# A change to a kernel

A Trainium2 kernel in raw Bass. Each change is traced through the code before it is run; then its result is given, and at the end why.

## The inputs

From the reference program:

~~~python
kernel_name = 'mk_dlrm_tower_d1_rec_r8_b3b4ac'
~~~

The reference program's inputs, by name, type and shape:

~~~text
dense_ctx: float32 [512, 16]
ids: int32 [512, 40]
tbl_0: float32 [1000, 32]
tbl_1: float32 [125000, 32]
tbl_2: float32 [1250, 32]
tbl_3: float32 [1000, 32]
tbl_4: float32 [12500, 32]
tbl_5: float32 [1000, 32]
tbl_6: float32 [125000, 32]
tbl_7: float32 [12500, 32]
tbl_8: float32 [1250, 32]
tbl_9: float32 [125000, 32]
tbl_10: float32 [1250, 32]
tbl_11: float32 [1250, 32]
tbl_12: float32 [1250, 32]
tbl_13: float32 [1000, 32]
tbl_14: float32 [1000, 32]
tbl_15: float32 [12500, 32]
tbl_16: float32 [1250, 32]
tbl_17: float32 [1250, 32]
tbl_18: float32 [1250, 32]
tbl_19: float32 [1250, 32]
tbl_20: float32 [1250, 32]
tbl_21: float32 [12500, 32]
tbl_22: float32 [1250, 32]
tbl_23: float32 [12500, 32]
tbl_24: float32 [1250, 32]
tbl_25: float32 [1000, 32]
tbl_26: float32 [1250, 32]
tbl_27: float32 [1000, 32]
tbl_28: float32 [12500, 32]
tbl_29: float32 [1250, 32]
tbl_30: float32 [125000, 32]
tbl_31: float32 [125000, 32]
tbl_32: float32 [12500, 32]
tbl_33: float32 [1250, 32]
tbl_34: float32 [1250, 32]
tbl_35: float32 [1000, 32]
tbl_36: float32 [1250, 32]
tbl_37: float32 [1000, 32]
tbl_38: float32 [12500, 32]
tbl_39: float32 [1250, 32]
W_top1: float32 [32, 512]
b_top1: float32 [512]
W_top2: float32 [512, 256]
b_top2: float32 [256]
W_top3: float32 [256, 1]
L0_rec_W: float32 [780, 32, 32]
L0_rec_dense_w: float32 [780, 16]
L0_rec_dense_b: float32 [16]
L0_rec_gamma: float32 [16]
L0_rec_beta: float32 [16]
~~~

## The kernel

This version passes the check below.

~~~python
import numpy as np
import concourse.bass as bass
from concourse import mybir
from contextlib import ExitStack
B, F, E, D = 512, 40, 32, 16
CTX = 16
N1, N2 = 512, 256
LN_EPS = 0.001
P = 128
BT = B // P
R = P // E
G = F // R
ROWS_OF = [sum(range(1, j + 1)) for j in range(G)]
NBR = G * (G + 1) // 2
def build(nc, ids, tables, w_nat, w_dense, dense_b, gamma, beta, ctx_in, w1, b1, w2, b2, w3,
          ident_in, sel_in, out):
    fp32, i32 = mybir.dt.float32, mybir.dt.int32
    ALU, ACT, AX = mybir.AluOpType, mybir.ActivationFunctionType, mybir.AxisListType
    with ExitStack() as ctx:
        def sb(name, shape, dt=fp32):
            return ctx.enter_context(nc.sbuf_tensor(name, shape, dt))
        def pb(name, shape, dt=fp32):
            return ctx.enter_context(nc.psum_tensor(name, shape, dt))
        def sem(name):
            return ctx.enter_context(nc.semaphore(name))
        ids_sb = sb("ids_sb", [P, F, BT], i32)
        emb = sb("emb", [P, 2, BT, R, E])
        xT = sb("xT", [P, G, B])
        w_sb = sb("w_sb", [P, 2, G, P])
        wd_sb = sb("wd_sb", [P, NBR * R, D])
        prod = sb("prod", [P, 3, R, B])
        ident = sb("ident", [P, P])
        sel = sb("sel", [P, D])
        hT = sb("hT", [P, B])
        ones = sb("ones", [1, P])
        db_sb = sb("db_sb", [1, D])
        gcol = sb("gcol", [D + CTX, 1])
        bcol = sb("bcol", [D + CTX, 1])
        w1_sb = sb("w1_sb", [D + CTX, N1])
        b1_sb = sb("b1_sb", [P, N1 // P])
        w2_sb = sb("w2_sb", [P, N1 // P, N2])
        b2_sb = sb("b2_sb", [P, N2 // P])
        w3_sb = sb("w3_sb", [P, N2 // P])
        h_sb = sb("h_sb", [P, BT, D])
        sq = sb("sq", [P, BT, D])
        stat = sb("stat", [P, 4, BT])
        eps = sb("eps", [P, 1])
        warm = sb("warm", [P, 1])
        cat = sb("cat", [P, BT, D + CTX])
        catT = sb("catT", [D + CTX, B])
        a1 = sb("a1", [P, N1 // P, B])
        a2 = sb("a2", [P, N2 // P, B])
        y_sb = sb("y_sb", [1, B])
        t_ps = [pb(f"t_ps{i}", [P, 2, B]) for i in range(2)]
        hT_ps = pb("hT_ps", [P, B])
        x_ps = pb("x_ps", [P, B])
        m_ps = [pb(f"m_ps{i}", [P, B]) for i in range(2)]
        ids_in = sem("ids_in")
        gathered = [sem(f"gathered{j}") for j in range(G)]
        w_in = [sem(f"w_in{i}") for i in range(2)]
        consts_in = sem("consts_in")
        memset_done = sem("memset_done")
        x_turned = sem("x_turned")
        x_kept = sem("x_kept")
        t_ready = sem("t_ready")
        prod_ready = sem("prod_ready")
        summed = sem("summed")
        top_in = sem("top_in")
        h_copied = sem("h_copied")
        hb_ready = sem("hb_ready")
        ln = sem("ln")
        std_ready = sem("std_ready")
        cat_ready = sem("cat_ready")
        cat_turned = sem("cat_turned")
        catT_ready = sem("catT_ready")
        l1_ready = sem("l1_ready")
        a1_ready = sem("a1_ready")
        l2_ready = sem("l2_ready")
        a2_ready = sem("a2_ready")
        y_ready = sem("y_ready")
        y_kept = sem("y_kept")
        stored = sem("stored")
        block = ctx.enter_context(nc.Block())
        steps = [(J, I) for J in range(G) for I in range(J + 1)]
        width = {s: R if s[1] < s[0] else R - 1 for s in steps}
        NH = 2 * len(steps)
        @block.sync
        def _(sp):
            sp.dma_start(ids_sb[:], ids).then_inc(ids_in, 16)
            sp.dma_start(ident[:], ident_in).then_inc(consts_in, 16)
            for j in range(R):
                sp.dma_start(wd_sb[j * E:(j + 1) * E].rearrange("p k d -> p (k d)"),
                             w_dense[j:j + 1, :].to_broadcast([E, NBR * R * D])).then_inc(consts_in, 16)
            for J in range(G):
                if J >= 2:
                    sp.wait_ge(t_ready, 2 * ROWS_OF[J - 1])
                sp.dma_start(w_sb[:, J % 2, 0:J + 1, :],
                             w_nat[:, ROWS_OF[J] * P:(ROWS_OF[J] + J + 1) * P]
                             .rearrange("p (i c) -> p i c", c=P)).then_inc(w_in[J % 2], 16)
                if J == 1:
                    sp.wait_ge(memset_done, 1)
                    for dst, src in ((sel[:], sel_in), (db_sb[:], dense_b), (gcol[0:D], gamma),
                                     (bcol[0:D], beta), (w1_sb[:], w1), (b1_sb[:], b1),
                                     (w2_sb[:], w2.rearrange("(k p) n -> p k n", p=P)), (b2_sb[:], b2),
                                     (w3_sb[:], w3),
                                     (cat[:, :, D:], ctx_in.rearrange("(t p) c -> p t c", p=P))):
                        sp.dma_start(dst, src).then_inc(top_in, 16)
            sp.wait_ge(y_kept, 1)
            sp.dma_start(out, y_sb[:]).then_inc(stored, 16)
            sp.wait_ge(stored, 16)
        CONSTS1 = 16 * (1 + R)
        CONSTS = 16 * 10
        @block.gpsimd
        def _(pool):
            pool.wait_ge(ids_in, 16)
            for J in range(G):
                if J >= 2:
                    pool.wait_ge(x_turned, J - 1)
                for t in range(BT):
                    for r in range(R):
                        f = J * R + r
                        pool.indirect_dma_start(
                            emb[:, J % 2, t, r, :], None, tables[f],
                            bass.IndirectOffsetOnAxis(ap=ids_sb[:, f, t:t + 1], axis=0),
                        ).then_inc(gathered[J], 16)
        @block.scalar
        def _(act):
            act.wait_ge(memset_done, 1)
            act.activation(warm[:], eps[:], ACT.Sqrt)
            for J in range(G):
                act.wait_ge(x_turned, J + 1)
                act.activation(xT[:, J, :], x_ps[:], ACT.Copy).then_inc(x_kept, 1)
            act.wait_ge(summed, len(steps))
            for c in range(2):
                act.activation(hT[c * E:c * E + D, :], hT_ps[c * E:c * E + D, :], ACT.Copy).then_inc(h_copied, 1)
            act.wait_ge(ln, 4)
            act.activation(stat[:, 2, :], stat[:, 1, :], ACT.Sqrt, bias=eps[:], scale=1.0 / D).then_inc(std_ready, 1)
            act.wait_ge(cat_turned, 1)
            act.wait_ge(top_in, CONSTS)
            act.activation(catT[:], x_ps[0:D + CTX, :], ACT.Identity, bias=bcol[:], scale=gcol[:]).then_inc(catT_ready, 1)
            for c in range(N1 // P):
                act.wait_ge(l1_ready, c + 1)
                act.activation(a1[:, c, :], m_ps[c % 2][:], ACT.Relu, bias=b1_sb[:, c:c + 1]).then_inc(a1_ready, 1)
            for c in range(N2 // P):
                act.wait_ge(l2_ready, c + 1)
                act.activation(a2[:, c, :], m_ps[c % 2][:], ACT.Relu, bias=b2_sb[:, c:c + 1]).then_inc(a2_ready, 1)
            act.wait_ge(y_ready, 1)
            act.activation(y_sb[:], x_ps[0:1, :], ACT.Copy).then_inc(y_kept, 1)
        @block.vector
        def _(dve):
            dve.memset(hT[:], 0.0)
            dve.memset(ones[:], 1.0)
            dve.memset(gcol[:], 1.0)
            dve.memset(bcol[:], 0.0)
            dve.memset(eps[:], LN_EPS).then_inc(memset_done, 1)
            h = 0
            for s, (J, I) in enumerate(steps):
                for half in range(2):
                    n = min(2, width[J, I] - 2 * half)
                    dve.wait_ge(t_ready, h + 1)
                    if half == 0 and I == 0:
                        dve.wait_ge(x_kept, J + 1)
                    if half == 0 and s >= 3:
                        dve.wait_ge(summed, s - 2)
                    dve.tensor_tensor(
                        prod[:, s % 3, 2 * half:2 * half + n, :], t_ps[h % 2][:, 0:n, :],
                        xT[:, J:J + 1, :].to_broadcast([P, n, B]), ALU.mult).then_inc(prod_ready, 1)
                    h += 1
            dve.wait_ge(summed, len(steps))
            for c in range(2, R):
                dve.tensor_copy(hT[c * E:c * E + D, :], hT_ps[c * E:c * E + D, :]).then_inc(h_copied, 1)
            dve.wait_ge(hb_ready, 1)
            hb = m_ps[0][:, 0:BT * D].rearrange("p (t d) -> p t d", d=D)
            dve.tensor_reduce(stat[:, 0, :], hb, AX.X, ALU.add).then_inc(ln, 1)
            dve.wait_ge(ln, 1)
            dve.tensor_scalar(stat[:, 3, :], stat[:, 0, :], 1.0 / D, None, ALU.mult).then_inc(ln, 1)
            dve.wait_ge(ln, 2)
            dve.tensor_tensor(h_sb[:], hb, stat[:, 3, :].unsqueeze(2).to_broadcast([P, BT, D]), ALU.subtract).then_inc(ln, 1)
            dve.wait_ge(ln, 3)
            dve.tensor_tensor(sq[:], h_sb[:], h_sb[:], ALU.mult).then_inc(cat_ready, 1)
            dve.wait_ge(cat_ready, 1)
            dve.tensor_reduce(stat[:, 1, :], sq[:], AX.X, ALU.add).then_inc(ln, 1)
            dve.wait_ge(std_ready, 1)
            dve.reciprocal(stat[:, 0, :], stat[:, 2, :]).then_inc(ln, 1)
            dve.wait_ge(ln, 5)
            dve.tensor_tensor(cat[:, :, 0:D], h_sb[:], stat[:, 0, :].unsqueeze(2).to_broadcast([P, BT, D]), ALU.mult).then_inc(cat_ready, 1)
        @block.tensor
        def _(pe):
            h = 0
            opened = set()
            def reduce_step(s):
                J, I = steps[s]
                pe.wait_ge(prod_ready, 2 * (s + 1))
                for q in range(width[J, I]):
                    final = (s == len(steps) - 1) if q < R - 1 else (s == len(steps) - 2)
                    last = pe.matmul(hT_ps[q * E:q * E + D, :], wd_sb[:, s * R + q, :], prod[:, s % 3, q, :],
                                     start=q not in opened, stop=final)
                    opened.add(q)
                last.then_inc(summed, 1)
            pe.wait_ge(consts_in, CONSTS1)
            for s, (J, I) in enumerate(steps):
                if I == 0:
                    pe.wait_ge(gathered[J], 16 * R * BT)
                    if J >= 1:
                        pe.wait_ge(x_kept, J)
                    for t in range(BT):
                        last = pe.transpose(x_ps[:, t * P:(t + 1) * P],
                                            emb[:, J % 2, t, :, :].rearrange("p r e -> p (r e)"), ident[:])
                    last.then_inc(x_turned, 1)
                    pe.wait_ge(x_kept, J + 1)
                    pe.wait_ge(w_in[J % 2], 16 * (J // 2 + 1))
                for half in range(2):
                    n = min(2, width[J, I] - 2 * half)
                    if h >= 2:
                        pe.wait_ge(prod_ready, h - 1)
                    for k in range(n):
                        q = 2 * half + k
                        last = pe.matmul(t_ps[h % 2][:, k, :], w_sb[q * E:(q + 1) * E, J % 2, I, :],
                                         xT[q * E:(q + 1) * E, I, :], start=True, stop=True)
                    last.then_inc(t_ready, 1)
                    h += 1
                if s >= 1:
                    reduce_step(s - 1)
            reduce_step(len(steps) - 1)
            pe.wait_ge(h_copied, R)
            pe.wait_ge(top_in, CONSTS)
            for t in range(BT):
                o = m_ps[0][:, t * D:(t + 1) * D]
                pe.matmul(o, hT[:, t * P:(t + 1) * P], sel[:], start=True, stop=False)
                last = pe.matmul(o, ones[:], db_sb[:], start=False, stop=True)
            last.then_inc(hb_ready, 1)
            pe.wait_ge(cat_ready, 2)
            for t in range(BT):
                last = pe.transpose(x_ps[0:D + CTX, t * P:(t + 1) * P], cat[:, t, :], ident[:])
            last.then_inc(cat_turned, 1)
            pe.wait_ge(catT_ready, 1)
            for c in range(N1 // P):
                if c >= 2:
                    pe.wait_ge(a1_ready, c - 1)
                pe.matmul(m_ps[c % 2][:], w1_sb[:, c * P:(c + 1) * P], catT[:], start=True, stop=True).then_inc(l1_ready, 1)
            pe.wait_ge(a1_ready, N1 // P)
            for c in range(N2 // P):
                for k in range(N1 // P):
                    last = pe.matmul(m_ps[c % 2][:], w2_sb[:, k, c * P:(c + 1) * P], a1[:, k, :],
                                     start=k == 0, stop=k == N1 // P - 1)
                last.then_inc(l2_ready, 1)
            for k in range(N2 // P):
                pe.wait_ge(a2_ready, k + 1)
                last = pe.matmul(x_ps[0:1, :], w3_sb[:, k:k + 1], a2[:, k, :], start=k == 0, stop=k == N2 // P - 1)
            last.then_inc(y_ready, 1)
def kernel(**inputs):
    import concourse.bacc as bacc
    from concourse.bass_utils import run_bass_kernel_spmd
    a = {k: np.ascontiguousarray(v) for k, v in inputs.items()}
    arrays = {}
    arrays["ids"] = np.ascontiguousarray(a["ids"].reshape(BT, P, F).transpose(1, 2, 0).astype(np.int32, copy=False))
    for f in range(F):
        arrays[f"tbl_{f}"] = a[f"tbl_{f}"]
    pair = np.full((F, F), -1)
    pair[np.triu_indices(F, 1)] = np.arange(F * (F - 1) // 2)
    w_nat = np.zeros((R, E, NBR, R, E), a["L0_rec_W"].dtype)
    w_dense = np.zeros((R, NBR, R, D), a["L0_rec_dense_w"].dtype)
    for J in range(G):
        for I in range(J + 1):
            for q in range(R):
                for r in range(R):
                    p = pair[I * R + q, J * R + r]
                    if p >= 0:
                        w_nat[q, :, ROWS_OF[J] + I, r, :] = a["L0_rec_W"][p]
                        w_dense[r, ROWS_OF[J] + I, q, :] = a["L0_rec_dense_w"][p]
    arrays["w_nat"] = w_nat.reshape(P, NBR * P)
    arrays["w_dense"] = w_dense.reshape(R, NBR * R * D)
    arrays["dense_b"] = a["L0_rec_dense_b"].reshape(1, D)
    arrays["gamma"] = a["L0_rec_gamma"].reshape(D, 1)
    arrays["beta"] = a["L0_rec_beta"].reshape(D, 1)
    arrays["ctx_in"] = a["dense_ctx"]
    arrays["w1"] = a["W_top1"]
    arrays["b1"] = np.ascontiguousarray(a["b_top1"].reshape(N1 // P, P).T)
    arrays["w2"] = a["W_top2"]
    arrays["b2"] = np.ascontiguousarray(a["b_top2"].reshape(N2 // P, P).T)
    arrays["w3"] = np.ascontiguousarray(a["W_top3"].reshape(N2 // P, P).T)
    arrays["ident_in"] = np.eye(P, dtype=np.float32)
    arrays["sel_in"] = np.concatenate([np.eye(E, D, dtype=np.float32)] * R, axis=0)
    nc = bacc.Bacc("TRN2", target_bir_lowering=False, num_devices=1)
    ap = {n: nc.dram_tensor(n, v.shape, mybir.dt.from_np(v.dtype), kind="ExternalInput").ap() for n, v in arrays.items()}
    out = nc.dram_tensor("out", (B, 1), mybir.dt.float32, kind="ExternalOutput").ap()
    tables = [ap.pop(f"tbl_{f}") for f in range(F)]
    build(nc, tables=tables, out=out.rearrange("b o -> o b"), **ap)
    r = run_bass_kernel_spmd(nc, [arrays], core_ids=[0])
    return r.results[0]["out"]
~~~

## The check

Each version is built for the chip and then run in the instruction-level simulator with its race detector on. The run must end, and the outputs must be finite and agree with the reference within bounds. A version can fail by a data race, a semaphore race, a deadlock, NaN or inf, wrong values, a read of memory that it has not written, or a refusal by the build. The simulator fills memory that was never written with NaN and refuses most reads of bytes that still belong to an earlier tile. The race detector takes semaphore waits and drains, with what follows from them, as order. Queue order serves between TensorE's matmuls and transposes, except in the row-tile case below; on another engine it does not order a compute instruction's write after an earlier compute instruction's read, whatever the distance. It also counts as data races, when nothing orders them, two engines on one PSUM bank and 32-partition quadrant, reads included; two matmuls from different row tiles of one tiling mode into one bank and quadrant; and two Pool instructions in which different Q7 cores both read or both write the same 16 partitions, the cores being counted from each operand's start partition. A wait on an engine's compute instruction covers its earlier compute instructions. Most reads of SBUF or PSUM bytes last written under another tensor's name are refused, padding included.

## Change 1, to the kernel above

~~~diff
--- before.py
+++ after.py
@@ -12,9 +12,15 @@
 G = F // R
 ROWS_OF = [sum(range(1, j + 1)) for j in range(G)]
 NBR = G * (G + 1) // 2
+HALVES = 2
+BH = B // HALVES
+TH = BH // P
+CR = 5
+NC = NBR // CR
+HIGH_BITS = 0xFFFFF000
 def build(nc, ids, tables, w_nat, w_dense, dense_b, gamma, beta, ctx_in, w1, b1, w2, b2, w3,
-          ident_in, sel_in, out):
-    fp32, i32 = mybir.dt.float32, mybir.dt.int32
+          ident_in, sel_in, w_parts, out):
+    fp32, f32r, i32, u32 = mybir.dt.float32, mybir.dt.float32r, mybir.dt.int32, mybir.dt.uint32
     ALU, ACT, AX = mybir.AluOpType, mybir.ActivationFunctionType, mybir.AxisListType
     with ExitStack() as ctx:
         def sb(name, shape, dt=fp32):
@@ -23,52 +29,69 @@
             return ctx.enter_context(nc.psum_tensor(name, shape, dt))
         def sem(name):
             return ctx.enter_context(nc.semaphore(name))
+        w_stack = sb("w_stack", [P, R, NBR, P], f32r)
+        x_stack = sb("x_stack", [P, G, R, BH], f32r)
+        xT = sb("xT", [P, 3, BH])
+        emb = sb("emb", [P, 3, TH, R, E])
+        emb_parts = sb("emb_parts", [P, 2, TH, R, 2, 2 * E])
+        wd_sb = sb("wd_sb", [P, NBR * R, D])
+        prod = sb("prod", [P, 3, R, BH])
         ids_sb = sb("ids_sb", [P, F, BT], i32)
-        emb = sb("emb", [P, 2, BT, R, E])
-        xT = sb("xT", [P, G, B])
-        w_sb = sb("w_sb", [P, 2, G, P])
-        wd_sb = sb("wd_sb", [P, NBR * R, D])
-        prod = sb("prod", [P, 3, R, B])
         ident = sb("ident", [P, P])
+        early = sb("early", [P, 4 * CR * P])
+        w_low = early[:, 0:2 * CR * P].rearrange("p (u c) -> p u c", u=2)
+        w_high = early[:, 2 * CR * P:].rearrange("p (u c) -> p u c", u=2)
+        w2_sb = early[:, 0:N1 // P * N2].rearrange("p (k n) -> p k n", n=N2)
+        a1 = early[:, N1 // P * N2:N1 // P * (N2 + BH)].rearrange("p (k b) -> p k b", b=BH)
+        a2 = early[:, N1 // P * (N2 + BH):].rearrange("p (k b) -> p k b", b=BH)
+        w1_sb = sb("w1_sb", [D + CTX, N1])
         sel = sb("sel", [P, D])
-        hT = sb("hT", [P, B])
+        hT = sb("hT", [P, BH])
         ones = sb("ones", [1, P])
         db_sb = sb("db_sb", [1, D])
         gcol = sb("gcol", [D + CTX, 1])
         bcol = sb("bcol", [D + CTX, 1])
-        w1_sb = sb("w1_sb", [D + CTX, N1])
         b1_sb = sb("b1_sb", [P, N1 // P])
-        w2_sb = sb("w2_sb", [P, N1 // P, N2])
         b2_sb = sb("b2_sb", [P, N2 // P])
         w3_sb = sb("w3_sb", [P, N2 // P])
-        h_sb = sb("h_sb", [P, BT, D])
-        sq = sb("sq", [P, BT, D])
-        stat = sb("stat", [P, 4, BT])
+        h_sb = sb("h_sb", [P, TH, D])
+        sq = sb("sq", [P, TH, D])
+        total = sb("total", [P, TH])
+        mean = sb("mean", [P, TH])
+        var = sb("var", [P, TH])
+        std = sb("std", [P, TH])
+        rstd = sb("rstd", [P, TH])
         eps = sb("eps", [P, 1])
         warm = sb("warm", [P, 1])
         cat = sb("cat", [P, BT, D + CTX])
-        catT = sb("catT", [D + CTX, B])
-        a1 = sb("a1", [P, N1 // P, B])
-        a2 = sb("a2", [P, N2 // P, B])
-        y_sb = sb("y_sb", [1, B])
-        t_ps = [pb(f"t_ps{i}", [P, 2, B]) for i in range(2)]
-        hT_ps = pb("hT_ps", [P, B])
-        x_ps = pb("x_ps", [P, B])
-        m_ps = [pb(f"m_ps{i}", [P, B]) for i in range(2)]
+        catT = sb("catT", [D + CTX, BH])
+        y_sb = sb("y_sb", [1, BH])
+        t_ps = [pb(f"t_ps{i}", [P, R, BH]) for i in range(2)]
+        hT_ps = pb("hT_ps", [P, HALVES, BH])
+        x_ps = [pb(f"x_ps{i}", [P, 2, BH]) for i in range(2)]
+        top_ps = pb("top_ps", [P, BH])
         ids_in = sem("ids_in")
-        gathered = [sem(f"gathered{j}") for j in range(G)]
+        gathered = [sem(f"gathered{g}") for g in range(HALVES * G)]
         w_in = [sem(f"w_in{i}") for i in range(2)]
+        w_split = sem("w_split")
+        w_stored = [sem(f"w_stored{i}") for i in range(2)]
+        w_stacked = [sem(f"w_stacked{c}") for c in range(NC)]
         consts_in = sem("consts_in")
+        top_in = sem("top_in")
         memset_done = sem("memset_done")
+        high_ready = sem("high_ready")
+        w_high_ready = sem("w_high_ready")
+        x_split = sem("x_split")
+        x_doubled = sem("x_doubled")
         x_turned = sem("x_turned")
         x_kept = sem("x_kept")
         t_ready = sem("t_ready")
         prod_ready = sem("prod_ready")
         summed = sem("summed")
-        top_in = sem("top_in")
         h_copied = sem("h_copied")
         hb_ready = sem("hb_ready")
         ln = sem("ln")
+        var_ready = sem("var_ready")
         std_ready = sem("std_ready")
         cat_ready = sem("cat_ready")
         cat_turned = sem("cat_turned")
@@ -81,173 +104,306 @@
         y_kept = sem("y_kept")
         stored = sem("stored")
         block = ctx.enter_context(nc.Block())
-        steps = [(J, I) for J in range(G) for I in range(J + 1)]
-        width = {s: R if s[1] < s[0] else R - 1 for s in steps}
-        NH = 2 * len(steps)
+        NG = HALVES * G
+        NS = HALVES * NBR
+        FILLS = R // 2 + 1
+        CONSTS = 16 * (1 + R)
+        TOP = 16 * 10
+        def blocks(I, J):
+            return R if I < J else R - 1
+        def top_stage(half, J):
+            return J if half == 1 and 0 <= J < TOP_STAGES else None
+        def top_bank(half, n):
+            return x_ps[0][:, 0, :] if half == HALVES - 1 and n % 2 else top_ps[:]
+        TOP_STAGES = 5
         @block.sync
         def _(sp):
             sp.dma_start(ids_sb[:], ids).then_inc(ids_in, 16)
+            def load(c):
+                if c >= 2:
+                    sp.wait_ge(w_stored[c % 2], 32 * (c // 2))
+                sp.dma_start(w_low[:, c % 2, :], w_nat[:, c * CR * P:(c + 1) * CR * P]).then_inc(w_in[c % 2], 16)
+            def store(c):
+                sp.wait_ge(w_split, c + 1)
+                cols = slice(c * CR * P, (c + 1) * CR * P)
+                sp.dma_start(w_parts[0, :, cols], w_high[:, c % 2, :]).then_inc(w_stored[c % 2], 16)
+                sp.dma_start(w_parts[1, :, cols], w_low[:, c % 2, :]).then_inc(w_stored[c % 2], 16)
+            def stack(c):
+                sp.wait_ge(w_stored[c % 2], 32 * (c // 2 + 1))
+                for slot in range(4):
+                    src = w_parts[slot // 2, :, c * CR * P:(c + 1) * CR * P]
+                    sp.dma_start(w_stack[slot * E:(slot + 1) * E, :, c * CR:(c + 1) * CR, :].bitcast(fp32)
+                                 .rearrange("e q k c -> e q (k c)"),
+                                 src.rearrange("(q e) c -> e q c", e=E)).then_inc(w_stacked[c], 16)
+            load(0)
+            load(1)
             sp.dma_start(ident[:], ident_in).then_inc(consts_in, 16)
-            for j in range(R):
-                sp.dma_start(wd_sb[j * E:(j + 1) * E].rearrange("p k d -> p (k d)"),
-                             w_dense[j:j + 1, :].to_broadcast([E, NBR * R * D])).then_inc(consts_in, 16)
-            for J in range(G):
-                if J >= 2:
-                    sp.wait_ge(t_ready, 2 * ROWS_OF[J - 1])
-                sp.dma_start(w_sb[:, J % 2, 0:J + 1, :],
-                             w_nat[:, ROWS_OF[J] * P:(ROWS_OF[J] + J + 1) * P]
-                             .rearrange("p (i c) -> p i c", c=P)).then_inc(w_in[J % 2], 16)
-                if J == 1:
-                    sp.wait_ge(memset_done, 1)
-                    for dst, src in ((sel[:], sel_in), (db_sb[:], dense_b), (gcol[0:D], gamma),
-                                     (bcol[0:D], beta), (w1_sb[:], w1), (b1_sb[:], b1),
-                                     (w2_sb[:], w2.rearrange("(k p) n -> p k n", p=P)), (b2_sb[:], b2),
-                                     (w3_sb[:], w3),
-                                     (cat[:, :, D:], ctx_in.rearrange("(t p) c -> p t c", p=P))):
-                        sp.dma_start(dst, src).then_inc(top_in, 16)
-            sp.wait_ge(y_kept, 1)
-            sp.dma_start(out, y_sb[:]).then_inc(stored, 16)
-            sp.wait_ge(stored, 16)
-        CONSTS1 = 16 * (1 + R)
-        CONSTS = 16 * 10
+            for c in range(NC):
+                store(c)
+                stack(c)
+                if c + 2 < NC:
+                    load(c + 2)
+                if c == 0:
+                    for j in range(R):
+                        sp.dma_start(wd_sb[j * E:(j + 1) * E].rearrange("p k d -> p (k d)"),
+                                     w_dense[j:j + 1, :].to_broadcast([E, NBR * R * D])).then_inc(consts_in, 16)
+            sp.wait_ge(memset_done, 1)
+            for c in (NC - 2, NC - 1):
+                sp.wait_ge(w_stored[c % 2], 32 * (c // 2 + 1))
+            for dst, src in ((sel[:], sel_in), (db_sb[:], dense_b), (gcol[0:D], gamma),
+                             (bcol[0:D], beta), (w1_sb[:], w1), (b1_sb[:], b1),
+                             (w2_sb, w2.rearrange("(k p) n -> p k n", p=P)), (b2_sb[:], b2),
+                             (w3_sb[:], w3),
+                             (cat[:, :, D:], ctx_in.rearrange("(t p) c -> p t c", p=P))):
+                sp.dma_start(dst, src).then_inc(top_in, 16)
+            for half in range(HALVES):
+                sp.wait_ge(y_kept, half + 1)
+                sp.dma_start(out[:, half * BH:(half + 1) * BH], y_sb[:]).then_inc(stored, 16)
+            sp.wait_ge(stored, 16 * HALVES)
         @block.gpsimd
         def _(pool):
             pool.wait_ge(ids_in, 16)
-            for J in range(G):
-                if J >= 2:
-                    pool.wait_ge(x_turned, J - 1)
-                for t in range(BT):
+            for g in range(NG):
+                half, J = divmod(g, G)
+                if g >= 3:
+                    pool.wait_ge(x_split, g - 2)
+                    pool.wait_ge(x_turned, FILLS * (g - 2))
+                for t in range(TH):
                     for r in range(R):
                         f = J * R + r
                         pool.indirect_dma_start(
-                            emb[:, J % 2, t, r, :], None, tables[f],
-                            bass.IndirectOffsetOnAxis(ap=ids_sb[:, f, t:t + 1], axis=0),
-                        ).then_inc(gathered[J], 16)
+                            emb[:, g % 3, t, r, :], None, tables[f],
+                            bass.IndirectOffsetOnAxis(ap=ids_sb[:, f, half * TH + t:half * TH + t + 1], axis=0),
+                        ).then_inc(gathered[g], 16)
         @block.scalar
         def _(act):
+            def double_group(g):
+                act.wait_ge(x_split, g + 1)
+                if g >= 2:
+                    act.wait_ge(x_turned, FILLS * (g - 1))
+                act.activation(emb_parts[:, g % 2, :, :, 1, :], emb_parts[:, g % 2, :, :, 0, :],
+                               ACT.Copy).then_inc(x_doubled, 1)
+            def keep_group(g):
+                J = g % G
+                for k in range(FILLS):
+                    n = FILLS * g + k
+                    act.wait_ge(x_turned, n + 1)
+                    if k < FILLS - 1:
+                        act.activation(x_stack[:, J, 2 * k:2 * k + 2, :], x_ps[n % 2][:], ACT.Copy).then_inc(x_kept, 1)
+                    else:
+                        if g >= 3:
+                            act.wait_ge(prod_ready, NBR * ((g - 3) // G) + ROWS_OF[(g - 3) % G] + (g - 3) % G + 1)
+                        act.activation(xT[:, g % 3, :], x_ps[n % 2][:, 0, :], ACT.Copy).then_inc(x_kept, 1)
+            def top(half, stage):
+                if stage == 0:
+                    act.wait_ge(summed, NBR * (half + 1))
+                    for c in range(2):
+                        act.activation(hT[c * E:c * E + D, :], hT_ps[c * E:c * E + D, half, :],
+                                       ACT.Copy).then_inc(h_copied, 1)
+                if stage == 1:
+                    act.wait_ge(var_ready, half + 1)
+                    act.activation(std[:], var[:], ACT.Sqrt, bias=eps[:], scale=1.0 / D).then_inc(std_ready, 1)
+                if stage == 2:
+                    act.wait_ge(cat_turned, half + 1)
+                    if half == 0:
+                        act.wait_ge(top_in, TOP)
+                    act.activation(catT[:], top_ps[0:D + CTX, :], ACT.Identity, bias=bcol[:],
+                                   scale=gcol[:]).then_inc(catT_ready, 1)
+                if stage == 3:
+                    for c in range(N1 // P):
+                        act.wait_ge(l1_ready, N1 // P * half + c + 1)
+                        act.activation(a1[:, c, :], top_bank(half, c), ACT.Relu, bias=b1_sb[:, c:c + 1]).then_inc(a1_ready, 1)
+                if stage == 4:
+                    for c in range(N2 // P):
+                        act.wait_ge(l2_ready, N2 // P * half + c + 1)
+                        act.activation(a2[:, c, :], top_bank(half, c), ACT.Relu, bias=b2_sb[:, c:c + 1]).then_inc(a2_ready, 1)
+                    act.wait_ge(y_ready, half + 1)
+                    if half == 1:
+                        act.wait_ge(stored, 16)
+                    act.activation(y_sb[:], top_ps[0:1, :], ACT.Copy).then_inc(y_kept, 1)
             act.wait_ge(memset_done, 1)
             act.activation(warm[:], eps[:], ACT.Sqrt)
-            for J in range(G):
-                act.wait_ge(x_turned, J + 1)
-                act.activation(xT[:, J, :], x_ps[:], ACT.Copy).then_inc(x_kept, 1)
-            act.wait_ge(summed, len(steps))
-            for c in range(2):
-                act.activation(hT[c * E:c * E + D, :], hT_ps[c * E:c * E + D, :], ACT.Copy).then_inc(h_copied, 1)
-            act.wait_ge(ln, 4)
-            act.activation(stat[:, 2, :], stat[:, 1, :], ACT.Sqrt, bias=eps[:], scale=1.0 / D).then_inc(std_ready, 1)
-            act.wait_ge(cat_turned, 1)
-            act.wait_ge(top_in, CONSTS)
-            act.activation(catT[:], x_ps[0:D + CTX, :], ACT.Identity, bias=bcol[:], scale=gcol[:]).then_inc(catT_ready, 1)
-            for c in range(N1 // P):
-                act.wait_ge(l1_ready, c + 1)
-                act.activation(a1[:, c, :], m_ps[c % 2][:], ACT.Relu, bias=b1_sb[:, c:c + 1]).then_inc(a1_ready, 1)
-            for c in range(N2 // P):
-                act.wait_ge(l2_ready, c + 1)
-                act.activation(a2[:, c, :], m_ps[c % 2][:], ACT.Relu, bias=b2_sb[:, c:c + 1]).then_inc(a2_ready, 1)
-            act.wait_ge(y_ready, 1)
-            act.activation(y_sb[:], x_ps[0:1, :], ACT.Copy).then_inc(y_kept, 1)
+            for g in range(NG):
+                half, J = divmod(g, G)
+                double_group(g)
+                keep_group(g)
+                if top_stage(half, J - 1) is not None:
+                    top(0, top_stage(half, J - 1))
+            for stage in range(TOP_STAGES):
+                top(1, stage)
         @block.vector
         def _(dve):
+            def split_chunk(c):
+                dve.wait_ge(w_in[c % 2], 16 * (c // 2 + 1))
+                if c >= 2:
+                    dve.wait_ge(w_stored[c % 2], 32 * (c // 2))
+                dve.tensor_scalar(w_high[:, c % 2, :].bitcast(u32), w_low[:, c % 2, :].bitcast(u32),
+                                  HIGH_BITS, None, ALU.bitwise_and).then_inc(w_high_ready, 1)
+                dve.wait_ge(w_high_ready, c + 1)
+                dve.tensor_tensor(w_low[:, c % 2, :], w_low[:, c % 2, :], w_high[:, c % 2, :],
+                                  ALU.subtract).then_inc(w_split, 1)
+            def split_group(g):
+                dve.wait_ge(gathered[g], 16 * R * TH)
+                if g >= 2:
+                    dve.wait_ge(x_turned, FILLS * (g - 1))
+                x = emb[:, g % 3].rearrange("p t r e -> p (t r) e")
+                parts = emb_parts[:, g % 2, :, :, 0, :].rearrange("p t r (s e) -> p (t r) s e", e=E)
+                dve.tensor_scalar(parts[:, :, 0, :].bitcast(u32), x.bitcast(u32), HIGH_BITS, None,
+                                  ALU.bitwise_and).then_inc(high_ready, 1)
+                dve.wait_ge(high_ready, g + 1)
+                dve.tensor_tensor(parts[:, :, 1, :], x, parts[:, :, 0, :], ALU.subtract).then_inc(x_split, 1)
+            def top(half, stage):
+                if stage == 0:
+                    dve.wait_ge(summed, NBR * (half + 1))
+                    for c in range(2, R):
+                        dve.tensor_copy(hT[c * E:c * E + D, :], hT_ps[c * E:c * E + D, half, :]).then_inc(h_copied, 1)
+                if stage == 1:
+                    hb = top_ps[:, 0:TH * D].rearrange("p (t d) -> p t d", d=D)
+                    dve.wait_ge(hb_ready, half + 1)
+                    dve.tensor_reduce(total[:], hb, AX.X, ALU.add).then_inc(ln, 1)
+                    dve.wait_ge(ln, 5 * half + 1)
+                    dve.tensor_scalar(mean[:], total[:], 1.0 / D, None, ALU.mult).then_inc(ln, 1)
+                    dve.wait_ge(ln, 5 * half + 2)
+                    dve.tensor_tensor(h_sb[:], hb, mean[:].unsqueeze(2).to_broadcast([P, TH, D]),
+                                      ALU.subtract).then_inc(ln, 1)
+                    dve.wait_ge(ln, 5 * half + 3)
+                    dve.tensor_tensor(sq[:], h_sb[:], h_sb[:], ALU.mult).then_inc(ln, 1)
+                    dve.wait_ge(ln, 5 * half + 4)
+                    dve.tensor_reduce(var[:], sq[:], AX.X, ALU.add).then_inc(var_ready, 1)
+                    dve.wait_ge(std_ready, half + 1)
+                    dve.reciprocal(rstd[:], std[:]).then_inc(ln, 1)
+                    dve.wait_ge(ln, 5 * half + 5)
+                    dve.tensor_tensor(cat[:, half * TH:(half + 1) * TH, 0:D], h_sb[:],
+                                      rstd[:].unsqueeze(2).to_broadcast([P, TH, D]), ALU.mult).then_inc(cat_ready, 1)
             dve.memset(hT[:], 0.0)
             dve.memset(ones[:], 1.0)
             dve.memset(gcol[:], 1.0)
             dve.memset(bcol[:], 0.0)
             dve.memset(eps[:], LN_EPS).then_inc(memset_done, 1)
-            h = 0
-            for s, (J, I) in enumerate(steps):
-                for half in range(2):
-                    n = min(2, width[J, I] - 2 * half)
-                    dve.wait_ge(t_ready, h + 1)
-                    if half == 0 and I == 0:
-                        dve.wait_ge(x_kept, J + 1)
-                    if half == 0 and s >= 3:
+            chunk = 0
+            while chunk < 3:
+                split_chunk(chunk)
+                chunk += 1
+            split_group(0)
+            s = 0
+            for g in range(NG):
+                half, J = divmod(g, G)
+                for I in range(J + 1):
+                    if I == J and g + 1 < NG:
+                        split_group(g + 1)
+                    dve.wait_ge(t_ready, s + 1)
+                    if I == 0:
+                        dve.wait_ge(x_kept, FILLS * (g + 1))
+                    if s >= 3:
                         dve.wait_ge(summed, s - 2)
-                    dve.tensor_tensor(
-                        prod[:, s % 3, 2 * half:2 * half + n, :], t_ps[h % 2][:, 0:n, :],
-                        xT[:, J:J + 1, :].to_broadcast([P, n, B]), ALU.mult).then_inc(prod_ready, 1)
-                    h += 1
-            dve.wait_ge(summed, len(steps))
-            for c in range(2, R):
-                dve.tensor_copy(hT[c * E:c * E + D, :], hT_ps[c * E:c * E + D, :]).then_inc(h_copied, 1)
-            dve.wait_ge(hb_ready, 1)
-            hb = m_ps[0][:, 0:BT * D].rearrange("p (t d) -> p t d", d=D)
-            dve.tensor_reduce(stat[:, 0, :], hb, AX.X, ALU.add).then_inc(ln, 1)
-            dve.wait_ge(ln, 1)
-            dve.tensor_scalar(stat[:, 3, :], stat[:, 0, :], 1.0 / D, None, ALU.mult).then_inc(ln, 1)
-            dve.wait_ge(ln, 2)
-            dve.tensor_tensor(h_sb[:], hb, stat[:, 3, :].unsqueeze(2).to_broadcast([P, BT, D]), ALU.subtract).then_inc(ln, 1)
-            dve.wait_ge(ln, 3)
-            dve.tensor_tensor(sq[:], h_sb[:], h_sb[:], ALU.mult).then_inc(cat_ready, 1)
-            dve.wait_ge(cat_ready, 1)
-            dve.tensor_reduce(stat[:, 1, :], sq[:], AX.X, ALU.add).then_inc(ln, 1)
-            dve.wait_ge(std_ready, 1)
-            dve.reciprocal(stat[:, 0, :], stat[:, 2, :]).then_inc(ln, 1)
-            dve.wait_ge(ln, 5)
-            dve.tensor_tensor(cat[:, :, 0:D], h_sb[:], stat[:, 0, :].unsqueeze(2).to_broadcast([P, BT, D]), ALU.mult).then_inc(cat_ready, 1)
+                    n = blocks(I, J)
+                    dve.tensor_tensor(prod[:, s % 3, 0:n, :], t_ps[s % 2][:, 0:n, :],
+                                      xT[:, g % 3:g % 3 + 1, :].to_broadcast([P, n, BH]), ALU.mult).then_inc(prod_ready, 1)
+                    s += 1
+                for _ in range(2):
+                    if chunk < NC:
+                        split_chunk(chunk)
+                        chunk += 1
+                if top_stage(half, J) is not None:
+                    top(0, top_stage(half, J))
+            for stage in range(TOP_STAGES):
+                top(1, stage)
         @block.tensor
         def _(pe):
-            h = 0
-            opened = set()
-            def reduce_step(s):
-                J, I = steps[s]
-                pe.wait_ge(prod_ready, 2 * (s + 1))
-                for q in range(width[J, I]):
-                    final = (s == len(steps) - 1) if q < R - 1 else (s == len(steps) - 2)
-                    last = pe.matmul(hT_ps[q * E:q * E + D, :], wd_sb[:, s * R + q, :], prod[:, s % 3, q, :],
-                                     start=q not in opened, stop=final)
-                    opened.add(q)
+            def turn_group(g):
+                pe.wait_ge(x_split, g + 1)
+                pe.wait_ge(x_doubled, g + 1)
+                if g == 0:
+                    pe.wait_ge(consts_in, CONSTS)
+                for k in range(FILLS):
+                    n = FILLS * g + k
+                    if n >= 2:
+                        pe.wait_ge(x_kept, n - 1)
+                    for t in range(TH):
+                        cols = slice(t * P, (t + 1) * P)
+                        if k < FILLS - 1:
+                            for r in range(2):
+                                last = pe.transpose(x_ps[n % 2][:, r, cols],
+                                                    emb_parts[:, g % 2, t, 2 * k + r].rearrange("p s e -> p (s e)"),
+                                                    ident[:])
+                        else:
+                            last = pe.transpose(x_ps[n % 2][:, 0, cols],
+                                                emb[:, g % 3, t].rearrange("p r e -> p (r e)"), ident[:])
+                    last.then_inc(x_turned, 1)
+            def sum_step(s):
+                half, row = divmod(s, NBR)
+                pe.wait_ge(prod_ready, s + 1)
+                if row == 0 and half > 0:
+                    pe.wait_ge(h_copied, R * half)
+                J = max(j for j in range(G) if ROWS_OF[j] <= row)
+                for q in range(blocks(row - ROWS_OF[J], J)):
+                    final = row == (NBR - 1 if q < R - 1 else NBR - 2)
+                    last = pe.matmul(hT_ps[q * E:q * E + D, half, :], wd_sb[:, row * R + q, :], prod[:, s % 3, q, :],
+                                     start=row == (0 if q < R - 1 else 1), stop=final)
                 last.then_inc(summed, 1)
-            pe.wait_ge(consts_in, CONSTS1)
-            for s, (J, I) in enumerate(steps):
-                if I == 0:
-                    pe.wait_ge(gathered[J], 16 * R * BT)
-                    if J >= 1:
-                        pe.wait_ge(x_kept, J)
-                    for t in range(BT):
-                        last = pe.transpose(x_ps[:, t * P:(t + 1) * P],
-                                            emb[:, J % 2, t, :, :].rearrange("p r e -> p (r e)"), ident[:])
-                    last.then_inc(x_turned, 1)
-                    pe.wait_ge(x_kept, J + 1)
-                    pe.wait_ge(w_in[J % 2], 16 * (J // 2 + 1))
-                for half in range(2):
-                    n = min(2, width[J, I] - 2 * half)
-                    if h >= 2:
-                        pe.wait_ge(prod_ready, h - 1)
-                    for k in range(n):
-                        q = 2 * half + k
-                        last = pe.matmul(t_ps[h % 2][:, k, :], w_sb[q * E:(q + 1) * E, J % 2, I, :],
-                                         xT[q * E:(q + 1) * E, I, :], start=True, stop=True)
+            def top(half, stage):
+                if stage == 0:
+                    if half == 0:
+                        pe.wait_ge(top_in, TOP)
+                    pe.wait_ge(h_copied, R * (half + 1))
+                    for t in range(TH):
+                        o = top_ps[:, t * D:(t + 1) * D]
+                        pe.matmul(o, hT[:, t * P:(t + 1) * P], sel[:], start=True, stop=False)
+                        last = pe.matmul(o, ones[:], db_sb[:], start=False, stop=True)
+                    last.then_inc(hb_ready, 1)
+                if stage == 2:
+                    pe.wait_ge(cat_ready, half + 1)
+                    for t in range(TH):
+                        last = pe.transpose(top_ps[0:D + CTX, t * P:(t + 1) * P], cat[:, half * TH + t, :], ident[:])
+                    last.then_inc(cat_turned, 1)
+                if stage == 3:
+                    pe.wait_ge(catT_ready, half + 1)
+                    for c in range(N1 // P):
+                        lag = 2 if half == HALVES - 1 else 1
+                        if c >= lag:
+                            pe.wait_ge(a1_ready, N1 // P * half + c - lag + 1)
+                        pe.matmul(top_bank(half, c), w1_sb[:, c * P:(c + 1) * P], catT[:], start=True,
+                                  stop=True).then_inc(l1_ready, 1)
+                if stage == 4:
+                    pe.wait_ge(a1_ready, N1 // P * (half + 1))
+                    for c in range(N2 // P):
+                        if c == 1 and half < HALVES - 1:
+                            pe.wait_ge(a2_ready, N2 // P * half + 1)
+                        for k in range(N1 // P):
+                            last = pe.matmul(top_bank(half, c), w2_sb[:, k, c * P:(c + 1) * P], a1[:, k, :],
+                                             start=k == 0, stop=k == N1 // P - 1)
+                        last.then_inc(l2_ready, 1)
+                    pe.wait_ge(a2_ready, N2 // P * (half + 1))
+                    for k in range(N2 // P):
+                        last = pe.matmul(top_ps[0:1, :], w3_sb[:, k:k + 1], a2[:, k, :], start=k == 0,
+                                         stop=k == N2 // P - 1)
+                    last.then_inc(y_ready, 1)
+            turn_group(0)
+            s = 0
+            for g in range(NG):
+                half, J = divmod(g, G)
+                for I in range(J + 1):
+                    if I == J and g + 1 < NG:
+                        turn_group(g + 1)
+                    row = ROWS_OF[J] + I
+                    if half == 0 and row % CR == 0:
+                        pe.wait_ge(w_stacked[row // CR], 64)
+                    if I == 0:
+                        pe.wait_ge(x_kept, FILLS * (g + 1))
+                    if s >= 2:
+                        pe.wait_ge(prod_ready, s - 1)
+                    for q in range(blocks(I, J)):
+                        last = pe.matmul(t_ps[s % 2][:, q, :], w_stack[:, q, row, :], x_stack[:, I, q, :],
+                                         start=True, stop=True)
                     last.then_inc(t_ready, 1)
-                    h += 1
-                if s >= 1:
-                    reduce_step(s - 1)
-            reduce_step(len(steps) - 1)
-            pe.wait_ge(h_copied, R)
-            pe.wait_ge(top_in, CONSTS)
-            for t in range(BT):
-                o = m_ps[0][:, t * D:(t + 1) * D]
-                pe.matmul(o, hT[:, t * P:(t + 1) * P], sel[:], start=True, stop=False)
-                last = pe.matmul(o, ones[:], db_sb[:], start=False, stop=True)
-            last.then_inc(hb_ready, 1)
-            pe.wait_ge(cat_ready, 2)
-            for t in range(BT):
-                last = pe.transpose(x_ps[0:D + CTX, t * P:(t + 1) * P], cat[:, t, :], ident[:])
-            last.then_inc(cat_turned, 1)
-            pe.wait_ge(catT_ready, 1)
-            for c in range(N1 // P):
-                if c >= 2:
-                    pe.wait_ge(a1_ready, c - 1)
-                pe.matmul(m_ps[c % 2][:], w1_sb[:, c * P:(c + 1) * P], catT[:], start=True, stop=True).then_inc(l1_ready, 1)
-            pe.wait_ge(a1_ready, N1 // P)
-            for c in range(N2 // P):
-                for k in range(N1 // P):
-                    last = pe.matmul(m_ps[c % 2][:], w2_sb[:, k, c * P:(c + 1) * P], a1[:, k, :],
-                                     start=k == 0, stop=k == N1 // P - 1)
-                last.then_inc(l2_ready, 1)
-            for k in range(N2 // P):
-                pe.wait_ge(a2_ready, k + 1)
-                last = pe.matmul(x_ps[0:1, :], w3_sb[:, k:k + 1], a2[:, k, :], start=k == 0, stop=k == N2 // P - 1)
-            last.then_inc(y_ready, 1)
+                    if s >= 1:
+                        sum_step(s - 1)
+                    s += 1
+                if top_stage(half, J) is not None:
+                    top(0, top_stage(half, J))
+            sum_step(NS - 1)
+            for stage in range(TOP_STAGES):
+                top(1, stage)
 def kernel(**inputs):
     import concourse.bacc as bacc
     from concourse.bass_utils import run_bass_kernel_spmd
@@ -285,6 +441,7 @@
     ap = {n: nc.dram_tensor(n, v.shape, mybir.dt.from_np(v.dtype), kind="ExternalInput").ap() for n, v in arrays.items()}
     out = nc.dram_tensor("out", (B, 1), mybir.dt.float32, kind="ExternalOutput").ap()
     tables = [ap.pop(f"tbl_{f}") for f in range(F)]
-    build(nc, tables=tables, out=out.rearrange("b o -> o b"), **ap)
+    w_parts = nc.dram_tensor("w_parts", (2, P, NBR * P), mybir.dt.float32, kind="Internal").ap()
+    build(nc, tables=tables, w_parts=w_parts, out=out.rearrange("b o -> o b"), **ap)
     r = run_bass_kernel_spmd(nc, [arrays], core_ids=[0])
     return r.results[0]["out"]
~~~

### Trace

**1. The diff, in order.**
- Constants: HALVES=2, BH=256, TH=2, CR=5, NC=11, the mask `HIGH_BITS`, a DRAM scratch `w_parts`.
- SBUF: `w_stack` and `x_stack` (f32r), triple `emb` and `xT`, `emb_parts`, and one buffer `early` viewed as `w_low`, `w_high`, `w2_sb`, `a1`, `a2`. `stat` is split into five tensors.
- PSUM: `t_ps` [P,4,256] x2, `hT_ps` [P,2,256], `x_ps` x2, `top_ps`.
- Semaphores: 20 `gathered`, `w_stored` x2, 11 `w_stacked`, `x_split`, `x_doubled`, `high_ready`, `w_high_ready`, `var_ready`.
- SP: load, store and stack chunks. Pool: 20 groups. ACT, DVE and PE: 20 groups, with the top MLP of half 0 interleaved at J=0..4 of half 1 (on ACT at J=1..5).
- Host: `w_parts` is Internal.

**2. Space, bytes per partition.** 112640 (`w_stack`) + 40960 (`x_stack`) + 3072 (`xT`) + 3072 (`emb`) + 8192 (`emb_parts`) + 14080 (`wd_sb`) + 12288 (`prod`) = 194304. Adding `ids_sb` 640, `ident` 512, `early` 10240, `w1_sb` 2048, `sel` 64, `hT` 1024, `ones` 512 and `db_sb` 64 gives 209408. The gcol/bcol/b1/b2/w3 group is 40, `h_sb`+`sq` 256, the five statistics 40, `eps`+`warm` 8, `cat` 512, `catT` 1024, `y_sb` 1024: total 212312. The Trainium skill's SBUF page leaves about 208 KiB (about 212,800) after the DMA scratch. About 500 bytes remain; rounding the small tensors to 32 bytes adds 296 and still fits. Tight, and any builder reservation is unseen. PSUM: 2+2+1+1+1+1 = 8 banks, exactly full.

**3. Views of `early`.** 2560 elements: w2 takes 0..1023, a1 1024..2047, a2 2048..2559. Can w2 or a1 land on chunk data still in use? SP waits `w_stored` for chunks 9 (160) and 10 (192) before the top loads, and ACT waits `top_in` before writing a1. All views carry one tensor's name.

**4. Chunk pipeline.** c=0: `w_in[0]`>=16, mask, `w_high_ready`>=1, in-place subtract, `w_split`=1; two stores bring `w_stored[0]` to 32; four stack DMAs bring `w_stacked[0]` to 64. c=2: the load waits `w_stored[0]`>=32, and DVE waits the same before writing `w_high`. c=10: the load waits 160. Could `w_stored[0]` be met by a later chunk's stores? store(c+2) is issued after stack(c) has waited, so no. The DRAM read in stack waits for both stores in full. DVE splits chunks 0..2 first, then two per group, so all 11 are split by g=3; PE first needs chunk 3 at row 15 (J=5). SP never waits on PE here.

**5. Layout and arithmetic.** Weight slots 0..3 are hi,hi,lo,lo (`slot // 2`). The transpose of two copies of (hi,lo) gives hi,lo,hi,lo. The K=128 product therefore sums all four cross terms. The mask leaves 12 significant bits and the remainder fits about 12, so reduced f32r precision costs little. Bit-vector mode passes raw bits and takes a raw 32-bit immediate; 0xFFFFF000 is also exact in fp32. `w_stack` is filled through a bitcast to fp32, so its DMA does not cast on a hardware queue. The stack destination steps partitions only in dim 0: [32, 4, 640]. Whether the builder demands an f32r producer for a matmul operand is unseen.

**6. Group buffers.** Pool at g=3 waits `x_split`>=1 and `x_turned`>=3: both readers of `emb[:,0]` are done. split_group(2) waits `x_turned`>=3, and those transposes waited `x_doubled`, so ACT's read of `emb_parts` slot 0 is covered too. Fill n waits `x_kept`>=n-1, so fill n-2 has left `x_ps[n % 2]`. `xT[g % 3]` waits for `prod_ready` through group g-3: g=3 gives 1, g=13 gives 55+0+0+1=56, g=19 gives 55+21+6+1=83. These match the step counts.

**7. Does half 1 overwrite `x_stack` under a reader?** keep_group(10) writes J=0 after `x_turned`>=31. turn_group(10) is issued at g=9, I=9, after PE's I=0..8 matmuls; matmuls complete in program order, so reads of `x_stack[:,0]` have ended. Slot 9 is rewritten only at group 19.

**8. Step rings.** PE at s waits `prod_ready`>=s-1, freeing `t_ps[s % 2]`. DVE waits `summed`>=s-2, freeing `prod[:, s % 3]`. Diagonal blocks use n=3 on both sides, so q=3 is never read unwritten. For q=3 start is at row 1 and stop at row 53, both off-diagonal. Half 1's start clears bits across the `hT_ps` bank, but only after half 0 is summed and `h_copied`>=4; data remains.

**9. Deadlock at the interleave.** PE ends g=10 in top(0,0) waiting `h_copied`>=4. DVE supplies two after g=10. ACT supplies two only after keep_group(11), whose fills come from turn_group(11), already issued at g=10 before s=55. `summed`>=55 comes from sum_step(54) at s=55. Stage 1: ACT waits `var_ready` after keep_group(12), DVE waits `std_ready`; turn_group(12) was issued inside g=11, and the pair resolves. Stages 2, 3 and 4 repeat it with turn_group(13), (14), (15) ahead of the PE stage. No cycle.

**10. `top_ps`.** hb is read by DVE and released through `cat_ready`; the transposes are released by `catT_ready`; for c=1..3 in half 0 the wait is `a1_ready`>=c. Stage 4 waits 4, then `a2_ready` 1, then 2. Does anything order ACT's y read before PE's half-1 stage 0? PE waits `h_copied`>=8, and ACT's half-1 copies follow its y copy, so the wait covers it. In half 1 `x_ps[0]` is free through `x_kept`>=60; c=2 waits `a1_ready`>=5, c=3 waits 6.

**11. DVE reuse across halves.** `ln` takes five increments per half: the waits are 1..5 and 6..10. ACT's second write of `std` follows `var_ready`>=2, later than the old reciprocal. The second `rstd` write follows `std_ready`>=2, which follows a DVE completion later than the old `cat` multiply. The second `h_sb` write has `ln`>=7 before it. `hT` is rewritten after `summed`>=110, behind PE's half-0 reads.

**12. Output and other counts.** ACT waits `stored`>=16 before rewriting `y_sb`; the second store needs `y_kept`>=2, so the wait has one source. `consts_in` reaches 16*5=80=CONSTS, `top_in` 160=TOP, each `gathered` 16*8=128.

**13. Weighing.** No unordered pair, cycle or unwritten read was found. The riskiest new access is half 1's overwrite of `x_stack`, closed by `act.wait_ge(x_turned, n + 1)` behind PE order. Remaining doubt lies in the build: about 500 spare bytes of SBUF and f32r acceptance for DMA-filled weights. The forecast is a pass.

Verdict before the run: it passes the check (chance of passing: 80 in 100).

### Result

The version passed the check.

## Why change 1 passed

A near version failed with a data race:

~~~text
PsumBankConflict: PSUM bank conflict (core 0): Activation READ(hT_ps) and the earlier PE WRITE(hT_ps) both use PSUM bank 4, partitions 0-31, and nothing orders them: the earlier instruction is PE instruction #564 and engine Activation is only synchronized with PE instructions through #560.
Prior Instruction I-2248 :  PE Matmult wait:S[prod_ready]>=57 out=[dt.float32@hT_ps_set+256:[[512, 16], [1, 256]]] in=[dt.float32@prod_set+2048:[[3072, 128], [1, 256]], dt.float32@wd_sb_set+64:[[3520, 128], [1, 16]]] start_tensor_calc=False stop_tensor_calc=False tile_size=(128, 32) tile_position=(0, 0) 
[cut]
~~~

From that version to this one (the hunks that bear on the fault; 5 others are left out):

~~~diff
--- before.py
+++ after.py
@@ -113,5 +113,7 @@
             return R if I < J else R - 1
         def top_stage(half, J):
-            return J - 1 if half == 1 and 1 <= J <= TOP_STAGES else None
+            return J if half == 1 and 0 <= J < TOP_STAGES else None
+        def top_bank(half, n):
+            return x_ps[0][:, 0, :] if half == HALVES - 1 and n % 2 else top_ps[:]
         TOP_STAGES = 5
         @block.sync
@@ -332,4 +334,6 @@
                 half, row = divmod(s, NBR)
                 pe.wait_ge(prod_ready, s + 1)
+                if row == 0 and half > 0:
+                    pe.wait_ge(h_copied, R * half)
                 J = max(j for j in range(G) if ROWS_OF[j] <= row)
                 for q in range(blocks(row - ROWS_OF[J], J)):
~~~

The easiest place to break is `hT_ps`. It is [P, 2, 256] fp32, so both halves of the batch share one 2 KiB bank. ACT and DVE copy half 0 out of it while PE wants to accumulate half 1 there.

In the near version `top_stage` returned `J - 1` for J from 1, so PE met the stage-0 wait on `h_copied` only after group 11. By then it had issued `sum_step(55)` and `sum_step(56)`. The message's write is the latter's q=0 matmul: `prod_ready` >= 57, `hT_ps_set+256` (half 1), `prod_set+2048` (slot 56 % 3 = 2), `wd_sb_set+64` (row 1). ACT reached its copy after `keep_group(12)`. #560 is likely the last transpose of `turn_group(12)`: three diagonal matmuls follow it, then #564.

Now `pe.wait_ge(h_copied, R * half)` holds `sum_step(55)` until all four copies are done. With `top_stage` returning `J`, PE also meets `pe.wait_ge(h_copied, R * (half + 1))` at the end of group 10, before that step. By the code, the wait at the end of group 10 would order this pair alone. The wait in `sum_step(55)` with the old `top_stage` would deadlock: ACT's copies follow `keep_group(12)`, which needs `turn_group(12)`, and PE issues that only after `sum_step(55)`. A version with only one of the two changes was not run.

The rule, in the check and in the Trainium skill's PSUM page, is that two engines must not be unordered on one bank and quadrant, even in different columns.

On a chip. No chip run of this version is shown, and a pass in the simulator leaves that open.

The trace in hindsight. The forecast was right. Steps 8 and 9 decided it: half 1 starts "only after half 0 is summed and h_copied>=4", and "PE ends g=10 in top(0,0)" without a cycle. Step 8 treated the wait as a matter of cleared bits and did not name the bank shared by ACT or DVE reads and PE writes. Step 13 ranked `x_stack` as riskiest, while the near run broke at `hT_ps`. The byte total 212312 and the waits 56, 83 and 60 recount correctly. The pass settles the doubt left open in step 2, and that in step 5 only for this kernel: the build accepts the remaining space and these f32r weights, DMA-filled from the Internal `w_parts`.

To carry over. When a kernel is split into halves that share a PSUM bank in different columns, check that the first matmul of the next half waits for every copy out of the previous half, and recheck this when the stage holding that wait is moved.
